# Building the layer-1 diagonal matrices on the Scalar engine instead of GpSimd, and merging the layer-0 top-two selection into one pass

A Trainium2 kernel in raw Bass, reviewed for correctness before it was run.

## The reference

~~~python
import numpy as np
import jax
import jax.numpy as jnp
def _softmax(x, axis=-1):
    return jax.nn.softmax(x, axis=axis)
def _gelu(x):
    return jax.nn.gelu(x, approximate=True)
def _silu(x):
    return jax.nn.silu(x)
def _sigmoid(x):
    return jax.nn.sigmoid(x)
def _layernorm(x, axis=-1, eps=1e-05):
    m = jnp.mean(x, axis=axis, keepdims=True)
    v = jnp.var(x, axis=axis, keepdims=True)
    return (x - m) / jnp.sqrt(v + eps)
def _scatter_add(tgt, idx, src, axis=0):
    return tgt.at[idx].add(src)
def _segment_sum(src, seg, n):
    return jax.ops.segment_sum(src, seg, n)
kernel_name = 'mk_seq_postln_d2_jaxref_r8_4fcd9f'
def setup_inputs(seed: int=0):
    np.random.seed(seed)
    _w = jnp.asarray
    def _L0_attn_setup():
        import jax, jax.numpy as jnp
        import numpy as np
        B, S, H = (8, 256, 128)
        key = jax.random.key(seed)
        k1, k2, k3 = jax.random.split(key, 3)
        x = jax.random.normal(k1, (B, S, H), dtype=jnp.float32)
        W_qkv = jax.random.normal(k2, (3 * H, H), dtype=jnp.float32) / np.sqrt(H)
        W_out = jax.random.normal(k3, (H, H), dtype=jnp.float32) / np.sqrt(H)
        return {'x': x, 'W_qkv': W_qkv, 'W_out': W_out}
    _L0_attn_in = _L0_attn_setup()
    def _L0_ffn_setup():
        import jax, jax.numpy as jnp
        import numpy as np
        D_MODEL = 128
        N_EXPERTS = 8
        TOP_K = 2
        HIDDEN = 4 * D_MODEL
        key = jax.random.key(seed)
        ks = jax.random.split(key, 6)
        B, S = (2, 256)
        x = jax.random.normal(ks[0], (B, S, D_MODEL), dtype=jnp.float32)
        shared_w1 = jax.random.normal(ks[1], (HIDDEN, D_MODEL), dtype=jnp.float32) * 0.02
        shared_w2 = jax.random.normal(ks[2], (D_MODEL, HIDDEN), dtype=jnp.float32) * 0.02
        experts_w1 = jax.random.normal(ks[3], (N_EXPERTS, HIDDEN, D_MODEL), dtype=jnp.float32) * 0.02
        experts_w2 = jax.random.normal(ks[4], (N_EXPERTS, D_MODEL, HIDDEN), dtype=jnp.float32) * 0.02
        gate_w = jax.random.normal(ks[5], (N_EXPERTS, D_MODEL), dtype=jnp.float32) * 0.02
        return {'x': x, 'shared_w1': shared_w1, 'shared_w2': shared_w2, 'experts_w1': experts_w1, 'experts_w2': experts_w2, 'gate_w': gate_w}
    _L0_ffn_in = _L0_ffn_setup()
    def _L1_attn_setup():
        import jax, jax.numpy as jnp
        import numpy as np
        D_MODEL, N_STATE, E_INNER, K_CONV, DT_RANK = (128, 16, 256, 4, 64)
        EPS = 1e-06
        def _silu(x):
            return x * jax.nn.sigmoid(x)
        def _rmsnorm(x, w):
            var = jnp.mean(x * x, axis=-1, keepdims=True)
            return x * jax.lax.rsqrt(var + EPS) * w
        def _causal_dwconv(x, conv_w):
            xc = jnp.swapaxes(x, 1, 2)
            xc = jnp.pad(xc, ((0, 0), (0, 0), (K_CONV - 1, 0)))
            y = jax.lax.conv_general_dilated(xc, conv_w, window_strides=(1,), padding='VALID', dimension_numbers=('NCL', 'OIL', 'NCL'), feature_group_count=E_INNER)
            return jnp.swapaxes(y, 1, 2)
        def _selective_scan(u, delta, A, Bm, Cm, Dp):
            def step(h, inp):
                d_t, B_t, C_t, u_t = inp
                dA = jnp.exp(d_t[..., None] * A)
                h = dA * h + (d_t * u_t)[..., None] * B_t[:, None, :]
                y = jnp.einsum('ben,bn->be', h, C_t)
                return (h, y)
            h0 = jnp.zeros((u.shape[0], E_INNER, N_STATE), u.dtype)
            xs = (jnp.swapaxes(delta, 0, 1), jnp.swapaxes(Bm, 0, 1), jnp.swapaxes(Cm, 0, 1), jnp.swapaxes(u, 0, 1))
            h_last, ys = jax.lax.scan(step, h0, xs)
            return (jnp.swapaxes(ys, 0, 1) + u * Dp, h_last)
        def _reference_tuple_inner(hidden_states, norm_w, W_in, conv_w, W_x, W_dt, b_dt, A_log, D_param, W_out):
            residual = hidden_states
            x = _rmsnorm(hidden_states, norm_w)
            xz = jnp.einsum('bld,de->ble', x, W_in)
            x_in, z = jnp.split(xz, 2, axis=-1)
            x_act = _silu(_causal_dwconv(x_in, conv_w))
            x_db = jnp.einsum('ble,er->blr', x_act, W_x)
            dt_lr = x_db[..., :DT_RANK]
            Bm = x_db[..., DT_RANK:DT_RANK + N_STATE]
            Cm = x_db[..., DT_RANK + N_STATE:]
            delta = jax.nn.softplus(jnp.einsum('blr,re->ble', dt_lr, W_dt) + b_dt)
            A = -jnp.exp(A_log)
            y, h_last = _selective_scan(x_act, delta, A, Bm, Cm, D_param)
            y = y * _silu(z)
            out = jnp.einsum('ble,ed->bld', y, W_out)
            return (residual + out, h_last)
        key = jax.random.key(seed)
        ks = jax.random.split(key, 8)
        B, L = (4, 128)
        hidden_states = jax.random.normal(ks[0], (B, L, D_MODEL), jnp.float32)
        norm_w = jnp.ones((D_MODEL,), jnp.float32)
        W_in = jax.random.normal(ks[1], (D_MODEL, 2 * E_INNER), jnp.float32) * D_MODEL ** (-0.5)
        conv_w = jax.random.normal(ks[2], (E_INNER, 1, K_CONV), jnp.float32) * K_CONV ** (-0.5)
        W_x = jax.random.normal(ks[3], (E_INNER, DT_RANK + 2 * N_STATE), jnp.float32) * E_INNER ** (-0.5)
        W_dt = jax.random.normal(ks[4], (DT_RANK, E_INNER), jnp.float32) * DT_RANK ** (-0.5)
        dt = jnp.exp(jax.random.uniform(ks[5], (E_INNER,)) * (np.log(0.1) - np.log(0.001)) + np.log(0.001))
        b_dt = dt + jnp.log(-jnp.expm1(-dt))
        A_log = jnp.log(jnp.broadcast_to(jnp.arange(1, N_STATE + 1, dtype=jnp.float32), (E_INNER, N_STATE)))
        D_param = jnp.ones((E_INNER,), jnp.float32)
        W_out = jax.random.normal(ks[6], (E_INNER, D_MODEL), jnp.float32) * E_INNER ** (-0.5)
        return {'hidden_states': hidden_states, 'norm_w': norm_w, 'W_in': W_in, 'conv_w': conv_w, 'W_x': W_x, 'W_dt': W_dt, 'b_dt': b_dt, 'A_log': A_log, 'D_param': D_param, 'W_out': W_out}
    _L1_attn_in = _L1_attn_setup()
    def _L1_ffn_setup():
        import jax, jax.numpy as jnp
        import numpy as np
        B, S, D = (4, 256, 128)
        E, F, TOP_K = (8, 512, 2)
        key = jax.random.key(seed)
        ks = jax.random.split(key, 8)
        sc_d = 1.0 / np.sqrt(D)
        sc_f = 1.0 / np.sqrt(F)
        return {'hidden_states': jax.random.normal(ks[0], (B, S, D), jnp.float32), 'w_router': jax.random.normal(ks[1], (D, E), jnp.float32) * sc_d, 'w_gate': jax.random.normal(ks[2], (E, D, F), jnp.float32) * sc_d, 'w_up': jax.random.normal(ks[3], (E, D, F), jnp.float32) * sc_d, 'w_down': jax.random.normal(ks[4], (E, F, D), jnp.float32) * sc_f, 'ws_gate': jax.random.normal(ks[5], (D, F), jnp.float32) * sc_d, 'ws_up': jax.random.normal(ks[6], (D, F), jnp.float32) * sc_d, 'ws_down': jax.random.normal(ks[7], (F, D), jnp.float32) * sc_f}
    _L1_ffn_in = _L1_ffn_setup()
    _d = {'L0_attn_x': _L0_attn_in['x'], 'L0_attn_W_qkv': _L0_attn_in['W_qkv'], 'L0_attn_W_out': _L0_attn_in['W_out'], 'L0_ffn_shared_w1': _L0_ffn_in['shared_w1'], 'L0_ffn_shared_w2': _L0_ffn_in['shared_w2'], 'L0_ffn_experts_w1': _L0_ffn_in['experts_w1'], 'L0_ffn_experts_w2': _L0_ffn_in['experts_w2'], 'L0_ffn_gate_w': _L0_ffn_in['gate_w'], 'L1_attn_norm_w': _L1_attn_in['norm_w'], 'L1_attn_W_in': _L1_attn_in['W_in'], 'L1_attn_conv_w': _L1_attn_in['conv_w'], 'L1_attn_W_x': _L1_attn_in['W_x'], 'L1_attn_W_dt': _L1_attn_in['W_dt'], 'L1_attn_b_dt': _L1_attn_in['b_dt'], 'L1_attn_A_log': _L1_attn_in['A_log'], 'L1_attn_D_param': _L1_attn_in['D_param'], 'L1_attn_W_out': _L1_attn_in['W_out'], 'L1_ffn_w_router': _L1_ffn_in['w_router'], 'L1_ffn_w_gate': _L1_ffn_in['w_gate'], 'L1_ffn_w_up': _L1_ffn_in['w_up'], 'L1_ffn_w_down': _L1_ffn_in['w_down'], 'L1_ffn_ws_gate': _L1_ffn_in['ws_gate'], 'L1_ffn_ws_up': _L1_ffn_in['ws_up'], 'L1_ffn_ws_down': _L1_ffn_in['ws_down']}
    _x0 = _d['L0_attn_x']
    _d['L0_attn_x'] = jax.random.normal(jax.random.fold_in(jax.random.key(seed), 1), (4, 512, 128), dtype=_x0.dtype)
    del _x0
    return _d
def reference(L0_attn_x, L0_attn_W_qkv, L0_attn_W_out, L0_ffn_shared_w1, L0_ffn_shared_w2, L0_ffn_experts_w1, L0_ffn_experts_w2, L0_ffn_gate_w, L1_attn_norm_w, L1_attn_W_in, L1_attn_conv_w, L1_attn_W_x, L1_attn_W_dt, L1_attn_b_dt, L1_attn_A_log, L1_attn_D_param, L1_attn_W_out, L1_ffn_w_router, L1_ffn_w_gate, L1_ffn_w_up, L1_ffn_w_down, L1_ffn_ws_gate, L1_ffn_ws_up, L1_ffn_ws_down):
    def _L0_attn_ref(x, W_qkv, W_out):
        import jax, jax.numpy as jnp
        import numpy as np
        B, S, H = (8, 256, 128)
        h = x.shape[-1]
        scale = 1.0 / np.sqrt(h).astype(np.float32)
        y = jnp.einsum('bsh,oh->bso', x, W_qkv).reshape(*x.shape, 3)
        q, k, v = (y[..., 0], y[..., 1], y[..., 2])
        scores = jnp.einsum('bqh,bkh->bqk', q, k) * scale
        attn = jax.nn.softmax(scores, axis=-1)
        ctx = jnp.einsum('bqk,bkh->bqh', attn, v)
        out = jnp.einsum('bsh,oh->bso', ctx, W_out)
        return out
    def _L0_ffn_ref(x, shared_w1, shared_w2, experts_w1, experts_w2, gate_w):
        import jax, jax.numpy as jnp
        import numpy as np
        D_MODEL = 128
        N_EXPERTS = 8
        TOP_K = 2
        HIDDEN = 4 * D_MODEL
        B, S, D = x.shape
        T = B * S
        x_flat = x.reshape(T, D)
        shared = jnp.einsum('td,dh->th', x_flat, shared_w1.T)
        shared = jnp.einsum('th,hd->td', jax.nn.silu(shared), shared_w2.T)
        gate_logits = x_flat @ gate_w.T
        top_k_gates, top_k_idx = jax.lax.top_k(gate_logits, TOP_K)
        top_k_gates = jax.nn.softmax(top_k_gates, axis=1)
        gates = jnp.zeros((T, N_EXPERTS), dtype=x.dtype)
        gates = gates.at[jnp.arange(T)[:, None], top_k_idx].set(top_k_gates)
        h = jnp.einsum('td,ehd->teh', x_flat, experts_w1)
        expert_out = jnp.einsum('teh,edh->ted', jax.nn.silu(h), experts_w2)
        selected = jnp.einsum('ted,te->td', expert_out, gates)
        return (shared + selected).reshape(B, S, D)
    def _L1_attn_ref(hidden_states, norm_w, W_in, conv_w, W_x, W_dt, b_dt, A_log, D_param, W_out):
        import jax, jax.numpy as jnp
        import numpy as np
        D_MODEL, N_STATE, E_INNER, K_CONV, DT_RANK = (128, 16, 256, 4, 64)
        EPS = 1e-06
        def _silu(x):
            return x * jax.nn.sigmoid(x)
        def _rmsnorm(x, w):
            var = jnp.mean(x * x, axis=-1, keepdims=True)
            return x * jax.lax.rsqrt(var + EPS) * w
        def _causal_dwconv(x, conv_w):
            xc = jnp.swapaxes(x, 1, 2)
            xc = jnp.pad(xc, ((0, 0), (0, 0), (K_CONV - 1, 0)))
            y = jax.lax.conv_general_dilated(xc, conv_w, window_strides=(1,), padding='VALID', dimension_numbers=('NCL', 'OIL', 'NCL'), feature_group_count=E_INNER)
            return jnp.swapaxes(y, 1, 2)
        def _selective_scan(u, delta, A, Bm, Cm, Dp):
            def step(h, inp):
                d_t, B_t, C_t, u_t = inp
                dA = jnp.exp(d_t[..., None] * A)
                h = dA * h + (d_t * u_t)[..., None] * B_t[:, None, :]
                y = jnp.einsum('ben,bn->be', h, C_t)
                return (h, y)
            h0 = jnp.zeros((u.shape[0], E_INNER, N_STATE), u.dtype)
            xs = (jnp.swapaxes(delta, 0, 1), jnp.swapaxes(Bm, 0, 1), jnp.swapaxes(Cm, 0, 1), jnp.swapaxes(u, 0, 1))
            h_last, ys = jax.lax.scan(step, h0, xs)
            return (jnp.swapaxes(ys, 0, 1) + u * Dp, h_last)
        def _reference_tuple_inner(hidden_states, norm_w, W_in, conv_w, W_x, W_dt, b_dt, A_log, D_param, W_out):
            residual = hidden_states
            x = _rmsnorm(hidden_states, norm_w)
            xz = jnp.einsum('bld,de->ble', x, W_in)
            x_in, z = jnp.split(xz, 2, axis=-1)
            x_act = _silu(_causal_dwconv(x_in, conv_w))
            x_db = jnp.einsum('ble,er->blr', x_act, W_x)
            dt_lr = x_db[..., :DT_RANK]
            Bm = x_db[..., DT_RANK:DT_RANK + N_STATE]
            Cm = x_db[..., DT_RANK + N_STATE:]
            delta = jax.nn.softplus(jnp.einsum('blr,re->ble', dt_lr, W_dt) + b_dt)
            A = -jnp.exp(A_log)
            y, h_last = _selective_scan(x_act, delta, A, Bm, Cm, D_param)
            y = y * _silu(z)
            out = jnp.einsum('ble,ed->bld', y, W_out)
            return (residual + out, h_last)
        return _reference_tuple_inner(hidden_states, norm_w, W_in, conv_w, W_x, W_dt, b_dt, A_log, D_param, W_out)[0]
    def _L1_ffn_ref(hidden_states, w_router, w_gate, w_up, w_down, ws_gate, ws_up, ws_down):
        import jax, jax.numpy as jnp
        import numpy as np
        B, S, D = (4, 256, 128)
        E, F, TOP_K = (8, 512, 2)
        b, s, d = hidden_states.shape
        x = hidden_states.reshape(-1, d)
        T = x.shape[0]
        num_experts = w_gate.shape[0]
        logits = x @ w_router
        probs = jax.nn.softmax(logits, axis=-1)
        top_w, top_i = jax.lax.top_k(probs, TOP_K)
        mult = top_w / (top_w.sum(axis=-1, keepdims=True) + 1e-08)
        w_full = jnp.zeros((T, num_experts), dtype=x.dtype).at[jnp.arange(T)[:, None], top_i].set(mult)
        out = jnp.zeros_like(x)
        for e in range(num_experts):
            h = jax.nn.silu(x @ w_gate[e]) * (x @ w_up[e])
            out = out + w_full[:, e:e + 1] * (h @ w_down[e])
        hs = jax.nn.silu(x @ ws_gate) * (x @ ws_up)
        out = out + hs @ ws_down
        return out.reshape(b, s, d)
    x = L0_attn_x
    x = _layernorm(x + _L0_attn_ref(x, L0_attn_W_qkv, L0_attn_W_out), axis=-1)
    x = _layernorm(x + _L0_ffn_ref(x, L0_ffn_shared_w1, L0_ffn_shared_w2, L0_ffn_experts_w1, L0_ffn_experts_w2, L0_ffn_gate_w), axis=-1)
    x = _layernorm(x + _L1_attn_ref(x, L1_attn_norm_w, L1_attn_W_in, L1_attn_conv_w, L1_attn_W_x, L1_attn_W_dt, L1_attn_b_dt, L1_attn_A_log, L1_attn_D_param, L1_attn_W_out), axis=-1)
    x = _layernorm(x + _L1_ffn_ref(x, L1_ffn_w_router, L1_ffn_w_gate, L1_ffn_w_up, L1_ffn_w_down, L1_ffn_ws_gate, L1_ffn_ws_up, L1_ffn_ws_down), axis=-1)
    return x
_drawn_inputs = setup_inputs
def setup_inputs(seed=0):
    import zlib
    import numpy as np
    out = dict(_drawn_inputs(seed))
    spreads = {'L1_attn_norm_w': (1.0, 0.2), 'L1_attn_D_param': (1.0, 0.2)}
    factors = {}
    for name, (base, spread) in spreads.items():
        noise = np.random.default_rng([zlib.crc32(name.encode()), seed]).standard_normal(out[name].shape)
        drawn = base * np.exp(spread * noise) if base else spread * noise
        out[name] = jnp.asarray(drawn.astype(out[name].dtype))
    for name, factor in factors.items():
        out[name] = (out[name] * factor).astype(out[name].dtype)
    return out
~~~

## The kernel before

This version passed the check below.

Parts that the change does not touch are left out, as marked.

~~~python
import numpy as np
import concourse.bass as bass
from concourse import mybir
from contextlib import ExitStack, contextmanager
F32 = mybir.dt.float32
BF16 = mybir.dt.bfloat16
I32 = mybir.dt.int32
U32 = mybir.dt.uint32
ALU = mybir.AluOpType
ACT = mybir.ActivationFunctionType
AXX = mybir.AxisListType.X
ds = bass.ds
P = 128
D = 128
NB = 4
S = 512
QT = S // P
T = NB * S
NT = T // P
NE = 8
HID = 512
HB = HID // P
ROUTED = (2 * T + NE * (P - 1)) // P
PAIRS = 2 * NT
RING = 8
BACK = 4 * T
EI = 256
EH = EI // P
NS = 16
KC = 4
DTR = 64
BC = 2 * NS
LN_EPS = 1e-5
RMS_EPS = 1e-6
SCALE = float(D) ** -0.5
NEVER = -3.0e38
class Steps:
    def __init__(self, eng, sem):
        self.eng, self.sem, self.n, self.marks = eng, sem, 0, 0
    def mark(self, ins):
        ins.then_inc(self.sem, 1)
        self.n = self.n + 1
        self.marks += 1
    def link(self, ins):
        self.mark(ins)
        self.eng.wait_ge(self.sem, self.n)
# ... lines 47 to 59 left out
def build(nc, a, out):
    ctx = ExitStack()
    with ctx:
        def sb(name, shape, dt=F32):
            return ctx.enter_context(nc.sbuf_tensor(name, shape, dt))
        def sem(name):
            return ctx.enter_context(nc.semaphore(name))
        xn_rows = nc.dram_tensor("xn_rows", (T, D), F32).ap()
        y_choice = nc.dram_tensor("y_choice", (2 * T, D), F32).ap()
        bc_rows = nc.dram_tensor("bc_rows", (NB * NS, 2 * S), F32).ap()
# ... lines 70 to 178 left out
        ps = ctx.enter_context(nc.psum_tensor("ps", [P, 8, 512], F32))
# ... lines 180 to 183 left out
        LOOSE = (0, 3)
# ... lines 185 to 251 left out
        GATE_AT = (1, 5, 8, 11)
# ... lines 253 to 259 left out
        def _(sp):
# ... lines 261 to 274 left out
            load_weights(ld_ss, (norm_w, "norm_w"), (w_in, "w_in"), (conv, "conv"), (b_dt, "b_dt"), (a_log, "a_log"), (d_par, "d_par"), (w_out, "w_out"))
            sp.dma_start(w_x[:, :, 0:DTR], a["w_dtl"]).then_inc(ld_ss, 16)
            sp.dma_start(w_x[:, :, DTR:DTR + BC], a["w_bc3"][:, :, 0:BC]).then_inc(ld_ss, 16)
            sp.dma_start(w_dt[0:DTR, :], a["w_dt"]).then_inc(ld_ss, 16)
            def keep_rows(l, b):
                sp.wait_ge(*normed_set[l].at(b + 1))
                sp.dma_start(xn_rows[ds(b * S, S), :].rearrange("(q p) d -> p q d", p=P),
                             x_seq(b) if l else normed[:, :, :]).then_inc(xs_stored[l].sem, 16)
            def moe(l):
                if l == 0:
# ... lines 285 to 298 left out
            def spread_rows(b):
# ... lines 300 to 304 left out
                for j in range(NS):
# ... lines 306 to 308 left out
                    if n >= 4:
                        sp.wait_ge(hc_set, n - 3)
                    sp.dma_start(bc_all[j % 4], bc_rows[n:n + 1, :].to_broadcast([P, 2 * S])).then_inc(bc_loaded[j % 4], 16)
            for b in range(NB):
                spread_rows(b)
# ... lines 314 to 320 left out
        def _(pe):
# ... lines 322 to 352 left out
            def score_rows(l, b):
                pe.wait_ge(*nT_set[l].at(b + 1))
                pe.wait_ge(qmT_set, min(b + 4, NB))
                if b > 0:
                    pe.wait_ge(*logits_set[l].at(b))
                for q in range(QT):
                    last = mm_(ps[:, 5, q * NE:(q + 1) * NE], nT_all[:, b * S + q * P:b * S + (q + 1) * P], gate[l][:, :],
                               start=True, stop=True)
                last.then_inc(logit_ps[l].sem, 1)
            def shared_up(l, b, blocks=range(HB)):
                pe.wait_ge(*nT_set[l].at(b + 1))
                for j in blocks:
                    n = b * HB + j
                    own = slice(NE * HID + j * P, NE * HID + (j + 1) * P)
                    if l == 0:
                        if b > 1:
                            pe.wait_ge(*sT_set[0].at(n - HB + 1))
                        mm_(bank(4 + j if b else j), w1[:, own], nT_all[:, b * S:(b + 1) * S], start=True, stop=True).then_inc(sh_ps[0].sem, 1)
                    else:
                        if n >= 2 * HB + 2:
# ... lines 373 to 386 left out
            def turn(b, q):
# ... lines 388 to 390 left out
                if q == 0 and b >= 2:
                    pe.wait_ge(*nT_set[0].at(b - 1))
                for k in range(QT):
                    last = tr(ps[:, 7, k * P:(k + 1) * P], probs[:, q, k * P:(k + 1) * P], ident[:, :])
# ... lines 395 to 442 left out
            def moe(l):
# ... lines 444 to 446 left out
                if l == 0:
                    pe.wait_ge(*logits_set[0].at(NB))
                def counts():
                    pe.wait_ge(*mask_set[l].at(1))
                    if l == 0:
                        pe.wait_ge(*sT_set[0].at(HB))
# ... lines 453 to 489 left out
                def step(i):
                    x, h, t, y = i + 2, i + 1, i, i - 1
                    if valid(x):
                        q = x % RING
                        pe.wait_ge(*xin_loaded[l][q].at((x // RING + 1) * 16))
                        wait_pos(pe, xT_set[l], x - 1 + l)
                        tr(bank(x_bank[l][x % 2], P), xin[q][:, 0:D], ident[:, :]).then_inc(x_ps[l].sem, 1)
                    if valid(h):
                        p = h % 2
# ... lines 499 to 522 left out
            moe(0)
            pe.wait_ge(ld_ss, 16 * 10)
            pe.wait_ge(diag_set, 2 + EH)
            pe.wait_ge(*yout_set[0].at(ROUTED))
            for k in range(2):
                mm_(bank(6 + k), ones[:, :], tap_diag[:, k * 512:(k + 1) * 512], start=True, stop=True)
            mm_(ps[0:DTR + 1, LOOSE[1], 0:EI], ones[:, 0:DTR + 1], bias_diag, start=True, stop=True).then_inc(taps_ps, 1)
            pe.wait_ge(*hT_set[0].at(ROUTED))
            shared_down(0, 2)
# ... lines 532 to 536 left out
            def turn_xn(x):
# ... lines 538 to 542 left out
                if x >= 3:
                    pe.wait_ge(*nT_set[1].at(x - 2))
                for q in range(QT):
                    last = tr(ps[:, LOOSE[0], q * P:(q + 1) * P], xn[:, q, :], ident[:, :])
# ... lines 547 to 576 left out
            def project_out(b):
                pe.wait_ge(yg_set, b + 1)
                pe.wait_ge(zs_set, min(b + 2, NB) * EH)
                if b > 0:
                    pe.wait_ge(*logits_set[1].at(b))
                for q in range(QT):
                    for h in range(EH):
# ... lines 584 to 586 left out
            def turn_normed(b):
                pe.wait_ge(*normed_set[1].at(b + 1))
                pe.wait_ge(zs_set, min(b + 3, NB) * EH)
                if b > 0:
                    pe.wait_ge(*nT_set[1].at(b))
                for q in range(QT):
                    last = tr(ps[:, LOOSE[0], q * P:(q + 1) * P], x_tile(b * QT + q), ident[:, :])
                last.then_inc(nT_ps[1].sem, 1)
            def route_out(b):
                pe.wait_ge(*nT_set[1].at(b + 1))
                pe.wait_ge(o_added, b + 1)
                for q in range(QT):
# ... lines 599 to 613 left out
            def shared_early(w, g):
                if w is wg:
                    if g == 0:
                        pe.wait_ge(ld_f1, 48)
                        pe.wait_ge(*nT_set[1].at(NB - 2))
                        pe.wait_ge(*logits_set[1].at(NB - 2))
                    else:
                        pe.wait_ge(wide_set, 2 * g)
# ... lines 622 to 625 left out
                for i in range(2):
                    b, j = divmod(2 * g + i, HB)
                    mm_(bank(LOOSE[i]), w[:, NE * HID + j * P:NE * HID + (j + 1) * P], nT_all[:, b * S:(b + 1) * S],
                        start=True, stop=True).then_inc(early_ps if w is wg else wide_ps, 1)
            def states(b):
                after, before = b > 0, b < NB - 1
# ... lines 632 to 687 left out
        def _(act):
            A = nc.scalar.activation
            steps = Steps(act, act_step)
            def cp(dst, src, **kw):
                return A(dst, src, ACT.Copy, **kw)
            act.wait_ge(w_ps, 1)
            cp(wqk[:, :], bank(5, P)).then_inc(w_set, 1)
            act.wait_ge(w_ps, 2)
            cp(wvo[:, :], bank(6, P)).then_inc(w_set, 1)
            def take_xbT(b):
                act.wait_ge(xbT_ps, b + 1)
                cp(xbT, bank(6)).then_inc(xbT_set, 1)
            def take_values(b):
                act.wait_ge(v_ps, b + 1)
                cp(v_all[:, ds(b * S, S)], bank(6)).then_inc(v_set, 1)
            def router(l, b, k=7):
                act.wait_ge(*nT_ps[l].at(b + 1))
                cp(nT_all[:, b * S:(b + 1) * S], bank(k)).then_inc(nT_set[l].sem, 1)
            def soften(b, q):
                act.wait_ge(nmax_set, b * QT + (q + 1))
                A(probs[:, q, :], bank(q), ACT.Exp, bias=nmx[:, q:q + 1], scale=SCALE,
                  accum_out=rs[:, q:q + 1]).then_inc(probs_set, 1)
            def attend(b):
                for q in range(QT):
                    act.wait_ge(pT_ps, b * QT + (q + 1))
                    cp(pT[q % 2], bank(7)).then_inc(pT_set, 1)
                    if b < NB - 1:
                        soften(b + 1, q)
# ... lines 716 to 723 left out
            for q in range(QT - 1):
                soften(0, q)
            take_xbT(1)
            soften(0, QT - 1)
            take_values(1)
            attend(0)
            act.dma_start(w1[:], a["w1"]).then_inc(ld_f0, 16)
            for b in range(1, NB - 1):
                attend(b)
            act.dma_start(w2[:], a["w2"]).then_inc(ld_f0, 16)
            attend(NB - 1)
            def shared_silu(l, b, blocks=range(HB)):
                for j in blocks:
                    n = b * HB + j
                    act.wait_ge(*sh_ps[l].at(n + 1 - 2 * HB * l))
                    if l == 0:
                        if b >= 2:
                            act.wait_ge(*sy_ps[0].at(b - 1))
                        A(sT[b % 2][:, j, :], bank(4 + j if b else j), ACT.Silu).then_inc(sT_set[0].sem, 1)
                    else:
                        if n >= 2 * HB + 2:
                            act.wait_ge(*sT_set[1].at(n - 1))
                        A(th[j % 2], bank(4 + j % 2), ACT.Silu)
                        cp(ga[j % 2], bank(6 + j % 2)).then_inc(gate_set[1].sem, 1)
            act.preload_act_table(ACT.Silu)
            shared_silu(0, 0, (0, 1, 2))
            router(0, NB - 1)
            shared_silu(0, 0, (3,))
            def moe(l):
                def exp_gaps():
                    act.wait_ge(*gap_set[l].at(1))
                    A(egap[:, :], gap[:, :], ACT.Exp).then_inc(egap_set[l].sem, 1)
                    if l:
                        act.wait_ge(*gap_set[l].at(2))
                        A(sc[:, :, :], l2[:, :, :], ACT.Exp).then_inc(egap_set[l].sem, 1)
                def step(i):
                    h, t, y = i + 1, i, i - 1
                    if valid(h):
                        p = h % 2
                        act.wait_ge(*h_ps[l].at(h + 1))
                        if l:
                            wait_pos(act, hs_set[l], h - 1)
                            A(th[p], bank(4 + p), ACT.Silu).then_inc(th_set[l].sem, 1)
                        else:
                            wait_pos(act, hT_ps[l], h - 1)
                            A(hs[p], bank(4 + p), ACT.Silu).then_inc(hs_set[l].sem, 1)
                    if valid(t):
                        p = i % 2
                        act.wait_ge(*hT_ps[l].at(t + 1))
                        wait_pos(act, y_ps[l], t - 1)
                        cp(hT[p], bank(2 + p)).then_inc(hT_set[l].sem, 1)
                    if valid(y):
                        q = y % RING
                        act.wait_ge(*y_ps[l].at(y + 1))
                        wait_pos(act, ys_sent[l][q], y // RING * 16)
                        cp(yout[q][:, :], bank(y_bank[l][y % 2], D)).then_inc(yout_set[l].sem, 1)
                if l == 0:
                    shared_silu(l, 1)
                    shared_silu(l, 2)
                exp_gaps()
                if l:
                    act.wait_ge(*sT_set[1].at(3 * HB))
                else:
                    shared_silu(l, 3)
                slot_steps(step)
            def last_norm(b):
                act.wait_ge(pull_set, b + 2)
                for t in range(b * QT, b * QT + QT):
                    last = A(x_tile(t), tile_of(base[1], t), ACT.Identity, bias=pull[:, t:t + 1], scale=inv2[:, 0, t:t + 1])
                last.then_inc(layer_out[1].sem, 1)
            moe(0)
            act.wait_ge(ld_ss, 16 * 10)
            A(a_neg[:, :], a_log[:, :], ACT.Exp).then_inc(a_set, 1)
            act.wait_ge(taps_ps, 1)
            cp(w_dt[DTR:DTR + 1, :], ps[DTR:DTR + 1, LOOSE[1], 0:EI]).then_inc(bias_set, 1)
            def scale_rows(x):
                if x == 0:
                    act.wait_ge(pull_set, 1)
                    for q in range(QT):
                        last = A(xn[:, q, :], tile_of(base[0], q), ACT.Identity, bias=pull[:, q:q + 1],
                                 scale=inv2[:, 1, q:q + 1])
                else:
                    act.wait_ge(rms_set, x)
                    act.wait_ge(*layer_out[0].at(x + 1))
                    act.wait_ge(xn_ps, x)
                    for q in range(QT):
                        last = A(xn[:, q, :], x_tile(x * QT + q), ACT.Copy, scale=rms[:, x * QT + q:x * QT + q + 1])
                last.then_inc(xn_set, 1)
            def take_xnT(x):
                act.wait_ge(xn_ps, x + 1)
                A(xnT[:, KC - 1:KC - 1 + S], bank(LOOSE[0]), ACT.Copy, scale=norm_w[:, 0:1]).then_inc(xnT_set, 1)
            def activate(x):
                for h in range(EH):
                    act.wait_ge(conv_ps, x * EH + (h + 1))
                    A(xa[:, h, :], bank(LOOSE[h]), ACT.Silu).then_inc(xa_set, 1)
            def activate_z(x, halves=range(EH)):
                for h in halves:
                    act.wait_ge(z_ps, x * EH + (h + 1))
                    if x >= 2:
                        act.wait_ge(yg_set, x - 1)
                    A(zs[x % 2][:, h, :], bank(LOOSE[h] if x > 0 else 6 + h), ACT.Silu).then_inc(zs_set, 1)
            def take_low(x):
                act.wait_ge(low_ps, x + 1)
                cp(dts[0:DTR, :], ps[0:DTR, LOOSE[0], :]).then_inc(dts_set, 1)
                if x > 0:
                    act.wait_ge(bc_stored, x * 32)
                cp(bc[DTR:DTR + BC, :], ps[DTR:DTR + BC, LOOSE[0], :]).then_inc(bc_set, 1)
            def soft_parts(x):
                act.wait_ge(dl_ps, x + 1)
# ... lines 833 to 837 left out
                if x == 0:
                    A(u2, u1, ACT.Exp, scale=-1.0).then_inc(exp_set, 1)
                else:
                    steps.link(A(u2, u1, ACT.Exp, scale=-1.0))
# ... lines 842 to 846 left out
            def soft_log(x):
# ... lines 848 to 850 left out
                else:
                    act.wait_ge(soft_one, x)
                A(u1 if x > 0 else u3, u1, ACT.Ln).then_inc(soft_ln, 1)
            def apply_norm(b):
                act.wait_ge(*rstd_set[1].at(b + 1))
# ... lines 856 to 859 left out
            def take_du(x):
                act.wait_ge(step_set, x)
                act.wait_ge(dbu_set, x * NS)
                cp(du, u1).then_inc(du_set, 1)
            def decay(n, j):
                if n >= 3:
# ... lines 866 to 876 left out
            def take_wide(g):
                if g > 0:
                    act.wait_ge(*sT_set[1].at(2 * g))
                for i in range(2):
                    act.wait_ge(wide_ps, 2 * g + i + 1)
                    cp(early_up[i], bank(LOOSE[i])).then_inc(wide_set, 1)
            def states(b):
                after, before = b > 0, b < NB - 1
# ... lines 885 to 936 left out
        def _(dve):
            V = nc.vector
# ... lines 939 to 943 left out
            def take_logits(l, b, k=5):
                dve.wait_ge(*logit_ps[l].at(b + 1))
                V.tensor_copy(logits[:].rearrange("p t e -> p (t e)")[:, ds(b * QT * NE, QT * NE)],
                              ps[:, k, 0:QT * NE]).then_inc(logits_set[l].sem, 1)
            def norm_stats(done):
                for q in range(QT):
# ... lines 950 to 955 left out
            NORM_STEPS = QT
# ... lines 957 to 962 left out
            def reuse(l, b):
                dve.wait_ge(*xs_stored[l].at(b * 16 + 16))
                dve.wait_ge(*kept[l].at(b + 1))
            def row_max(b):
                for q in range(QT):
                    dve.wait_ge(scores_ps, b * QT + (q + 1))
                    link(V.reduce_max(mx[:, q:q + 1], bank(q), AXX))
                    V.tensor_scalar(nmx[:, q:q + 1], mx[:, q:q + 1], -SCALE, None, ALU.mult).then_inc(nmax_set, 1)
            def attend(b):
                dve.wait_ge(probs_set, b * QT + QT)
# ... lines 973 to 983 left out
                dve.wait_ge(ctx_added, b + 1)
                norm_stats(lambda ins: ins.then_inc(stats_set[0].sem, 1))
                if b > 0:
                    take_logits(0, b - 1)
# ... lines 988 to 999 left out
            take_qm(1)
            dve.wait_ge(ld_x, 16)
            for b in range(NB):
                attend(b)
            EARLY = NT - QT
            def top_two(t0, t1, done=link):
                n = t1 - t0
                own = slice(t0, t1)
                def over_e(ap):
                    return ap.unsqueeze(2).to_broadcast([P, n, NE])
                src = logits
                for k in range(2):
                    link(V.reduce_max(mm[k][:, own], src[:, own, :], AXX))
                    link(V.tensor_tensor(eq[:, own, :], src[:, own, :], over_e(mm[k][:, own]), ALU.is_equal))
                    link(V.tensor_tensor(sc[:, own, :], eq[:, own, :], rank8[:, :].unsqueeze(1).to_broadcast([P, n, NE]), ALU.mult))
                    link(V.reduce_max(ms[k][:, own], sc[:, own, :], AXX))
                    link(V.tensor_tensor(oh[k][:, own, :], sc[:, own, :], over_e(ms[k][:, own]), ALU.is_equal))
                    if k == 0:
                        link(V.scalar_tensor_tensor(out=l2[:, own, :].rearrange("p t e -> p (t e)"),
                                                    in0=oh[0][:, own, :].rearrange("p t e -> p (t e)"), scalar=NEVER,
                                                    in1=logits[:, own, :].rearrange("p t e -> p (t e)"),
                                                    op0=ALU.mult, op1=ALU.add))
                        src = l2
                done(V.tensor_tensor(mask.rearrange("p e t -> p t e")[:, own, :], oh[0][:, own, :], oh[1][:, own, :], ALU.add))
            dve.wait_ge(*logits_set[0].at(NB - 1))
            top_two(0, EARLY)
            take_logits(0, NB - 1)
            def moe(l):
                tok_exp = [P, NT, NE]
                def over_e(ap):
                    return ap.unsqueeze(2).to_broadcast(tok_exp)
                def over_t(ap):
                    return ap.unsqueeze(1).to_broadcast(tok_exp)
                def routing():
                    dve.wait_ge(*logits_set[l].at(NB))
                    top_two(EARLY, NT, lambda ins: ins.then_inc(mask_set[l].sem, 1))
                    V.tensor_tensor(gap[:, :], mm[1][:, :], mm[0][:, :], ALU.subtract).then_inc(gap_set[l].sem, 1)
                    if l:
                        V.tensor_tensor(l2[:, :, :], logits[:, :, :], over_e(mm[0][:, :]),
                                        ALU.subtract).then_inc(gap_set[l].sem, 1)
                    dve.wait_ge(*count_ps[l].at(1))
                    flat = "p e t -> p (e t)"
                    link(V.tensor_tensor_scan(incl[:, :, :].rearrange(flat), carry[:, :, :].rearrange(flat), tiles_ps,
                                              0.0, ALU.mult, ALU.add))
                    link(V.tensor_scalar(cnt_i[:, :], incl[:, :, NT - 1], float(P - 1), None, ALU.add))
                    link(V.tensor_scalar(cnt_i[:, :], cnt_i[:, :], 7, None, ALU.arith_shift_right))
                    link(V.tensor_scalar(cnt[:, :], cnt_i[:, :], float(P), None, ALU.mult))
                    link(V.tensor_tensor_scan(ends[:, :], ones[:, 0:NE], cnt[:, :], 0.0, ALU.mult, ALU.add))
                    link(V.tensor_tensor(offs[:, :], ends[:, :], cnt[:, :], ALU.subtract))
                    link(V.tensor_tensor(incl[:, :, :].rearrange(flat), incl[:, :, :].rearrange(flat), tiles_ps, ALU.subtract))
                    V.tensor_tensor(pos[:, :, :], incl[:, :, :].rearrange("p e t -> p t e"),
                                    before_ps.rearrange("p (e t) -> p t e", e=NE), ALU.add).then_inc(counts_taken[l].sem, 1)
                    dve.wait_ge(*counts_taken[l].at(1))
                    link(V.tensor_tensor(pos[:, :, :], pos[:, :, :], over_t(offs[:, :]), ALU.add))
                    for k in range(2):
                        link(V.tensor_tensor(posk[:, :, :], pos[:, :, :], oh[k][:, :, :], ALU.mult))
                        link(V.reduce_sum(posf[:, k, :], posk[:, :, :], AXX))
                    link(V.tensor_copy(posi[:, :], posf[:, :, :].rearrange("p k t -> p (k t)")))
                    V.tensor_scalar(lane_i[:, :], posi[:, :], P - 1, None, ALU.bitwise_and)
                    link(V.tensor_scalar(slot_i[:, :], posi[:, :], 7, None, ALU.arith_shift_right))
                    V.tensor_copy(lane[:, :], lane_i[:, :])
                    link(V.tensor_copy(slot_of[:, :], slot_i[:, :]))
                    by_lane, by_slot = [P, PAIRS, P], [P, PAIRS, ROUTED]
                    link(V.tensor_tensor(slot_oh, slot_of[:, :].unsqueeze(2).to_broadcast(by_slot),
                                         count_up[:, 0:ROUTED].unsqueeze(1).to_broadcast(by_slot), ALU.is_equal))
                    V.tensor_tensor(marks[:, :, 0, :], slot_oh, group_no[:, :].unsqueeze(2).to_broadcast(by_slot), ALU.mult)
                    V.tensor_scalar(marks[:, :, 1, :], slot_oh, row_no[:, 0:1], None, ALU.mult)
                    if l:
                        dve.wait_ge(*sy_ps[1].at(2))
                    V.tensor_tensor(lane_oh, lane[:, :].unsqueeze(2).to_broadcast(by_lane),
                                    count_up[:, :].unsqueeze(1).to_broadcast(by_lane), ALU.is_equal).then_inc(onehot_set[l].sem, 1)
                    shp = [P, ROUTED, NE]
                    link(V.tensor_tensor(past[:, :, :], slot_row[:, :].unsqueeze(2).to_broadcast(shp),
# ... lines 1073 to 1125 left out
            def add_base(l, b):
                dve.wait_ge(*sy_ps[l].at(b + 1))
                dve.wait_ge(*(normed_set if l else kept)[l].at(b + 1))
                V.tensor_tensor(tiles(base[l][:, b * S:(b + 1) * S]), x_seq(b), tiles(bank(2 + b % 2)),
                                ALU.add).then_inc(base_set[l].sem, 1)
# ... lines 1131 to 1145 left out
            def variances(l, g):
# ... lines 1147 to 1149 left out
                V.tensor_scalar(spread[:, 1, own], v, 1.0 + RMS_EPS, RMS_EPS * LN_EPS, ALU.mult, ALU.add)
                V.tensor_scalar(spread[:, 0, own], v, LN_EPS, None, ALU.add).then_inc(var_set[l].sem, 1)
            def pull_mean(l, g):
                own = slice(g * QT, (g + 1) * QT)
# ... lines 1154 to 1175 left out
            V.tensor_tensor(w_conv[:, :, :], ps[:, 6:8, :].rearrange("p b (k e) -> p (b k) e", e=EI),
                            w_in[:, 0:EI].unsqueeze(1).to_broadcast([P, KC, EI]), ALU.mult).then_inc(taps_set, 1)
            def lost_part():
                dve.wait_ge(exp_set, 1)
                V.tensor_scalar(u1, u2, 1.0, None, ALU.add).then_inc(one_set, 1)
                dve.wait_ge(one_set, 1)
                link(V.scalar_tensor_tensor(out=u2, in0=u1, scalar=-1.0, in1=u2, op0=ALU.add, op1=ALU.subtract))
# ... lines 1183 to 1193 left out
            def add_residual(b):
# ... lines 1195 to 1199 left out
                dve.wait_ge(o_added, b + 1)
                norm_stats(lambda ins: ins.then_inc(stats_set[1].sem, 1))
            def state(n, j, between):
                dve.wait_ge(bc_loaded[j % 4], 16 * (n // 4 + 1))
# ... lines 1204 to 1253 left out
            add_residual(NB - 1)
            dve.wait_ge(*logits_set[1].at(NB - 1))
            top_two(0, EARLY)
            add_base(1, 0)
            take_logits(1, NB - 1, LOOSE[1])
            moe(1)
        @block.gpsimd
        def _(pool):
            G = nc.gpsimd
            steps = Steps(pool, pool_step)
            link = steps.link
            link(G.memset(ident[:, :], 0.0))
            G.affine_select(out=ident[:, :], in_=ident[:, :], compare_op=ALU.not_equal, fill=1.0, base=0,
                            pattern=[[-1, P]], channel_multiplier=1).then_inc(consts, 1)
            G.memset(ones[:, :], 1.0).then_inc(consts, 1)
            pool.wait_ge(consts, 2)
            G.affine_select(out=before[:, :], in_=ones[:, :], compare_op=ALU.is_gt, fill=0.0, base=0,
                            pattern=[[1, P]], channel_multiplier=-1).then_inc(consts, 1)
            link(G.memset(half[:, :, :], -0.5))
            link(G.memset(eps[:, 0, :], LN_EPS))
            G.memset(eps[:, 1, :], RMS_EPS).then_inc(consts, 1)
            pool.wait_ge(consts, 4)
            G.memset(dts[DTR:DTR + 1, :], 1.0).then_inc(consts, 1)
            pool.wait_ge(consts, 5)
            G.iota(rank8i[:, :], pattern=[[-1, NE]], base=NE, channel_multiplier=0).then_inc(consts, 1)
            G.iota(counti[:, :], pattern=[[1, P]], base=0, channel_multiplier=0).then_inc(consts, 1)
            G.iota(group_i[:, :], pattern=[[1, PAIRS]], base=0, channel_multiplier=0).then_inc(consts, 1)
            G.iota(row_i[:, :], pattern=[[1, 1]], base=1, channel_multiplier=1).then_inc(consts, 1)
            G.iota(slot_rowi[:, :], pattern=[[P, ROUTED]], base=0, channel_multiplier=0).then_inc(consts, 1)
            def diagonals():
                pool.wait_ge(ld_ss, 16 * 10)
                pool.wait_ge(*kept[0].at(NB))
                pool.wait_ge(*nT_set[0].at(NB))
                G.tensor_tensor(tap_diag.rearrange("p (k h e) -> p k h e", k=KC, h=EH),
                                ident[:, :].unsqueeze(1).unsqueeze(1).to_broadcast([P, KC, EH, P]),
                                conv[:, :, :].rearrange("p h k -> p k h").unsqueeze(3).to_broadcast([P, KC, EH, P]),
                                ALU.mult).then_inc(diag_set, 1)
                G.tensor_tensor(bias_diag.rearrange("p (h e) -> p h e", h=EH),
                                ident[:, :].unsqueeze(1).to_broadcast([P, EH, P]),
                                b_dt[:, :].unsqueeze(2).to_broadcast([P, EH, P]), ALU.mult).then_inc(diag_set, 1)
                for h in range(EH):
                    G.tensor_scalar(d_diag[h][:, :], ident[:, :], d_par[:, h:h + 1], None, ALU.mult)\
                        .then_inc(diag_set, 1)
            def inverse_std(l, b):
                pool.wait_ge(*stats_set[l].at(b + 1))
                link(G.tensor_tensor(mv[:, :, 1], mv[:, :, 1], eps[:, 0, 0:QT], ALU.add))
                pw = G.tensor_tensor(rstd[:, :], mv[:, :, 1], half[:, 0, 0:QT], ALU.pow)
                if l == 0:
                    pw.then_inc(rstd_set[l].sem, 1)
                else:
                    link(pw)
                    link(G.tensor_tensor(shift[:, :], mv[:, :, 0], rstd[:, :], ALU.mult))
                    G.tensor_scalar(shift[:, :], shift[:, :], -1.0, None, ALU.mult).then_inc(rstd_set[l].sem, 1)
            def inverse_group(l, g):
                own = slice(g * QT, (g + 1) * QT)
                pool.wait_ge(*var_set[l].at(g + 1))
                if l == 0 and g == 0:
                    G.tensor_tensor(inv2[:, 1, own], spread[:, 1, own], half[:, 1, own], ALU.pow).then_inc(first_inv, 1)
                some = slice(0, 1 if l or g == 0 else 2)
                G.tensor_tensor(inv2[:, some, own], spread[:, some, own], half[:, some, own], ALU.pow).then_inc(std_set[l].sem, 1)
            def shared_mult(b):
                for j in range(HB):
                    pool.wait_ge(*gate_set[1].at((b - 2) * HB + j + 1))
                    G.tensor_tensor(own_T[b][:, j, :], th[j % 2], ga[j % 2], ALU.mult).then_inc(sT_set[1].sem, 1)
            def mult_early(g):
                for i in range(2):
                    n = 2 * g + i
                    pool.wait_ge(wide_set, n + 1)
                    own = own_T[n // HB][:, n % HB, :]
                    G.tensor_tensor(own, own, early_up[i], ALU.mult).then_inc(sT_set[1].sem, 1)
            def norm_attention():
                def one(b):
                    inverse_std(0, b)
                    pool.wait_ge(*normed_set[0].at(b + 1))
                    G.tensor_copy(x_seq(b), normed[:, :, :]).then_inc(kept[0].sem, 1)
                one(0)
                with steps.loop(1, NB, 1) as b:
                    one(b)
            def step_size(x):
                pool.wait_ge(soft_one, x)
                link(G.tensor_tensor(u2, u2, u3, ALU.subtract))
                yield
                pool.wait_ge(soft_ln, x + 1)
                link(G.tensor_tensor(u2, u2, u1, ALU.add))
                yield
                pool.wait_ge(relu_set, x)
                G.tensor_tensor(delta[x % 2], delta[x % 2], u2, ALU.add).then_inc(delta_set, 1)
                yield
                pool.wait_ge(delta_set, x + 1)
                G.tensor_tensor(u1, delta[x % 2], xa, ALU.mult).then_inc(step_set, 1)
                yield
            def states(b):
                size = step_size(b + 1)
                for j in range(NS):
                    n = b * NS + j
                    pool.wait_ge(st_set, n + 1)
                    if n >= 4:
                        pool.wait_ge(y_sum, n - 3)
                    pool.wait_ge(bc_loaded[j % 4], 16 * (n // 4 + 1))
                    G.tensor_tensor(hc[j % 4], st[n % 3],
                                    bc_all[j % 4][:, S:2 * S].unsqueeze(1).to_broadcast([P, EH, S]), ALU.mult).then_inc(hc_set, 1)
                    if j == 4 and b > 0:
                        inverse_std(1, b - 1)
                    if j in (8, 10, 11, 12) and b < NB - 1:
                        next(size)
                    if b == NB - 1 and j - 2 in GATE_AT:
                        mult_early(GATE_AT.index(j - 2))
            def state_space():
                for g in range(NB):
                    inverse_group(0, g)
                for b in range(NB):
                    states(b)
                inverse_std(1, NB - 1)
            def moe(l):
                if l == 0:
                    diagonals()
                else:
                    shared_mult(2)
                pool.wait_ge(*idx_set[l].at(1))
                pool.wait_ge(*xs_stored[l].at(16 * NB))
                for i in range(ROUTED + RING):
                    if i < ROUTED:
                        if i >= RING:
                            pool.wait_ge(*x_ps[l].at(i - RING + 1))
                        G.indirect_dma_start(out=xin[i % RING][:, :], out_offset=None, in_=xn_rows,
                                             in_offset=bass.IndirectOffsetOnAxis(ap=source[:, i:i + 1], axis=0))\
                            .then_inc(xin_loaded[l][i % RING].sem, 16)
                    if i >= RING:
                        y = i - RING
                        pool.wait_ge(*yout_set[l].at(y + 1))
                        G.indirect_dma_start(out=y_choice, out_offset=bass.IndirectOffsetOnAxis(ap=dest[:, y:y + 1], axis=0),
                                             in_=yout[y % RING][:, :], in_offset=None, bounds_check=2 * T - 1,
                                             oob_is_err=False).then_inc(ys_sent[l][y % RING].sem, 16)
            norm_attention()
            moe(0)
            state_space()
            moe(1)
            pool.wait_ge(*sy_ps[1].at(1))
            shared_mult(3)
            for g in range(NB):
                inverse_group(1, g)
def kernel(**inputs):
# ... lines 1396 to 1401 left out
    put["woT"] = a["L0_attn_W_out"].T
    up = lambda w, shared: np.concatenate([w, shared[None]]).transpose(1, 0, 2).reshape(D, -1)
    down = lambda w, shared: (np.concatenate([w, shared[None]]).reshape(NE + 1, HB, P, D)
                              .transpose(2, 0, 1, 3).reshape(P, -1))
# ... lines 1406 to 1426 left out
    args = {k: nc.dram_tensor(f"in_{k}", v.shape, mybir.dt.from_np(v.dtype), kind="ExternalInput").ap()
            for k, v in put.items()}
    out = nc.dram_tensor("out", (T, D), F32, kind="ExternalOutput").ap()
# ... lines 1430 to 1433 left out
~~~

## The change

The diagonal matrices for the convolution taps, the dt bias and the D parameter move from GpSimd to the Scalar engine. There each 128-column block is a `Copy` of `ident` with a per-partition scale, issued between the shared-expert activations of blocks 1 and 2 in layer 0. This frees GpSimd to go straight to the layer-0 gathers. On the Vector engine the layer-0 top-two selection becomes one call over all 16 token tiles instead of an early call for 12 and a late call for 4, which saves a chain of small linked instructions.

~~~diff
--- before.py
+++ after.py
@@ -744,8 +744,18 @@
                         if n >= 2 * HB + 2:
                             act.wait_ge(*sT_set[1].at(n - 1))
                         A(th[j % 2], bank(4 + j % 2), ACT.Silu)
                         cp(ga[j % 2], bank(6 + j % 2)).then_inc(gate_set[1].sem, 1)
+            def diagonals():
+                act.wait_ge(ld_ss, 16 * 10)
+                for i, (tap, h) in enumerate((tap, h) for tap in range(KC) for h in range(EH)):
+                    last = cp(tap_diag[:, i * P:(i + 1) * P], ident[:, :], scale=conv[:, h, tap:tap + 1])
+                last.then_inc(diag_set, 1)
+                for h in range(EH):
+                    last = cp(bias_diag[:, h * P:(h + 1) * P], ident[:, :], scale=b_dt[:, h:h + 1])
+                last.then_inc(diag_set, 1)
+                for h in range(EH):
+                    cp(d_diag[h][:, :], ident[:, :], scale=d_par[:, h:h + 1]).then_inc(diag_set, 1)
             act.preload_act_table(ACT.Silu)
             shared_silu(0, 0, (0, 1, 2))
             router(0, NB - 1)
             shared_silu(0, 0, (3,))
@@ -778,8 +788,9 @@
                         wait_pos(act, ys_sent[l][q], y // RING * 16)
                         cp(yout[q][:, :], bank(y_bank[l][y % 2], D)).then_inc(yout_set[l].sem, 1)
                 if l == 0:
                     shared_silu(l, 1)
+                    diagonals()
                     shared_silu(l, 2)
                 exp_gaps()
                 if l:
                     act.wait_ge(*sT_set[1].at(3 * HB))
@@ -1020,10 +1031,8 @@
                                                     in1=logits[:, own, :].rearrange("p t e -> p (t e)"),
                                                     op0=ALU.mult, op1=ALU.add))
                         src = l2
                 done(V.tensor_tensor(mask.rearrange("p e t -> p t e")[:, own, :], oh[0][:, own, :], oh[1][:, own, :], ALU.add))
-            dve.wait_ge(*logits_set[0].at(NB - 1))
-            top_two(0, EARLY)
             take_logits(0, NB - 1)
             def moe(l):
                 tok_exp = [P, NT, NE]
                 def over_e(ap):
@@ -1031,9 +1040,9 @@
                 def over_t(ap):
                     return ap.unsqueeze(1).to_broadcast(tok_exp)
                 def routing():
                     dve.wait_ge(*logits_set[l].at(NB))
-                    top_two(EARLY, NT, lambda ins: ins.then_inc(mask_set[l].sem, 1))
+                    top_two(EARLY if l else 0, NT, lambda ins: ins.then_inc(mask_set[l].sem, 1))
                     V.tensor_tensor(gap[:, :], mm[1][:, :], mm[0][:, :], ALU.subtract).then_inc(gap_set[l].sem, 1)
                     if l:
                         V.tensor_tensor(l2[:, :, :], logits[:, :, :], over_e(mm[0][:, :]),
                                         ALU.subtract).then_inc(gap_set[l].sem, 1)
@@ -1279,22 +1288,8 @@
             G.iota(counti[:, :], pattern=[[1, P]], base=0, channel_multiplier=0).then_inc(consts, 1)
             G.iota(group_i[:, :], pattern=[[1, PAIRS]], base=0, channel_multiplier=0).then_inc(consts, 1)
             G.iota(row_i[:, :], pattern=[[1, 1]], base=1, channel_multiplier=1).then_inc(consts, 1)
             G.iota(slot_rowi[:, :], pattern=[[P, ROUTED]], base=0, channel_multiplier=0).then_inc(consts, 1)
-            def diagonals():
-                pool.wait_ge(ld_ss, 16 * 10)
-                pool.wait_ge(*kept[0].at(NB))
-                pool.wait_ge(*nT_set[0].at(NB))
-                G.tensor_tensor(tap_diag.rearrange("p (k h e) -> p k h e", k=KC, h=EH),
-                                ident[:, :].unsqueeze(1).unsqueeze(1).to_broadcast([P, KC, EH, P]),
-                                conv[:, :, :].rearrange("p h k -> p k h").unsqueeze(3).to_broadcast([P, KC, EH, P]),
-                                ALU.mult).then_inc(diag_set, 1)
-                G.tensor_tensor(bias_diag.rearrange("p (h e) -> p h e", h=EH),
-                                ident[:, :].unsqueeze(1).to_broadcast([P, EH, P]),
-                                b_dt[:, :].unsqueeze(2).to_broadcast([P, EH, P]), ALU.mult).then_inc(diag_set, 1)
-                for h in range(EH):
-                    G.tensor_scalar(d_diag[h][:, :], ident[:, :], d_par[:, h:h + 1], None, ALU.mult)\
-                        .then_inc(diag_set, 1)
             def inverse_std(l, b):
                 pool.wait_ge(*stats_set[l].at(b + 1))
                 link(G.tensor_tensor(mv[:, :, 1], mv[:, :, 1], eps[:, 0, 0:QT], ALU.add))
                 pw = G.tensor_tensor(rstd[:, :], mv[:, :, 1], half[:, 0, 0:QT], ALU.pow)
@@ -1364,12 +1359,12 @@
                 for b in range(NB):
                     states(b)
                 inverse_std(1, NB - 1)
             def moe(l):
-                if l == 0:
-                    diagonals()
+                if l:
+                    shared_mult(2)
                 else:
-                    shared_mult(2)
+                    pool.wait_ge(*kept[0].at(NB))
                 pool.wait_ge(*idx_set[l].at(1))
                 pool.wait_ge(*xs_stored[l].at(16 * NB))
                 for i in range(ROUTED + RING):
                     if i < ROUTED:
~~~

## The check

The check is the build for the chip, then a run in the instruction-level simulator with its race detector on. The run must end, and the outputs must be finite and agree with the reference within bounds. The ways it can end:

A. it passes
B. a data race: two accesses to the same memory (SBUF, PSUM or DRAM) that nothing orders, a PSUM bank conflict among them
C. a semaphore race: a wait that different increments can meet, or an increment or clear that is not ordered with a wait and can change what the wait sees
D. deadlock or hang: instructions wait on each other for ever, whether the build finds the cycle, the simulator stops, or the run times out
E. NaN or inf turns up in an output or on the way
F. wrong values: finite, but they differ from the reference by more than the check allows
G. a read of memory that was never written or still holds another tile's data, or an access out of bounds
H. the build refuses the kernel: no space, an operand or instruction that the hardware rules do not allow, or a check of the builder such as low-precision accumulation
I. the chip stops the program with an error

## The review, before the run

**Order of the diagonal buffers (least trusted).** `tap_diag` and `bias_diag` are used without `[:, :]`, so they are probably views of a larger buffer whose definition is not shown. The old GpSimd code waited for `ld_ss`, `kept[0].at(NB)` and `nT_set[0].at(NB)`. The new code waits only for `ld_ss`.
- `nT_set[0]`: the Scalar engine raises it itself in `router`. `router(0, NB - 1)` stands earlier in its stream and waits for `nT_ps[0].at(4)`. The Scalar engine is therefore behind the last transpose of `normed`, and behind the attention reads that PE issued before it.
- `kept[0]`: the Vector engine's `reuse` waits for the first three copies before `normed` is written again. Only GpSimd's copy of sequence 3 stays unordered with the new writes. That copy reads `normed` and writes `x_seq(3)`.
- `x_seq(3)` stays live for `add_base`, so it cannot share these bytes.
- If the views overlapped `normed`, the old code would already have raced with the row store in `keep_rows`, because `diagonals` ran before the `xs_stored` wait. The old version passed, so this overlap is very unlikely.
- Buffers used during routing or `moe(0)` are excluded the same way: the old writes were equally unordered with them.

**Readers of the diagonals.** PE waits for `diag_set, 2 + EH`, which is 4. The Scalar engine raises it once for the taps, once for the bias and twice for `d_diag`, also 4. Only the last of eight tap copies carries an increment. `scale_rows` and `last_norm` already use this form on the same engine. Later overwriters were ordered behind PE's reads, and still are.

**Inputs of the copies.** `ident` is ordered through PE, which used it before raising `nT_ps`. `conv`, `b_dt` and `d_par` are covered by the full count of ten loads, 160.

**Shapes and values.** `conv` is `p h k`, so `conv[:, h, tap:tap + 1]` is `[P, 1]`. Block `i = tap * EH + h` matches the old `(k h e)` layout. The eight blocks fill 1024 columns, which PE reads as two halves of 512. `ACT.Copy` with a pointer scale is already used in `take_xnT`. One times the value, or zero, gives the same numbers as the old product.

**Deadlock.** SP issues the `ld_ss` loads before it reaches `keep_rows`. The attention phase needs those row stores through `reuse`, so the loads are issued before the Scalar engine gets to `diagonals`. PE waits for `diag_set` only after `moe(0)`, and the Scalar engine writes the diagonals before its own slot steps. No cycle appears.

**GpSimd after the move.** It keeps `kept[0].at(NB)`, `idx_set` and `xs_stored`. The dropped `nT_set` wait is implied by `idx_set`: the indices follow routing, routing follows all logits, and `score_rows` waits for `nT_set`. GpSimd no longer reads any of the small weights.

**Top two.** For layer 0, `routing` waits for `logits_set[0].at(NB)` and then covers tiles 0 to 16. The mask is now one write with `mask_set`, and PE's count reads it after that wait. `mm`, `oh` and `l2` are linked before use. Layer 1 keeps its early call `top_two(0, EARLY)` and finishes with `EARLY` to `NT`. `Steps` counts in Python, so fewer links only lower later targets.

**PSUM.** `take_logits(0, NB - 1)` now runs sooner. PE still waits for `logits_set[0].at(NB)` at the start of `moe(0)`, before the later shared blocks reuse bank 5. The diagonals touch no PSUM.

**Numerics and initialisation.** All 16 logit tiles are written before selection. No formula changes.

Chances: A 0.87, B 0.06, C 0.01, D 0.02, E 0.005, F 0.015, G 0.01, H 0.01, I 0.00.
Forecast: A.

## The result

The version passed the check. It also gave the right result on a Trainium2 chip.

## An earlier try

An earlier version of this change failed with a data race:

~~~text
RaceCondition: Single-core race (core 0)
WRITE(rows) without proper synchronization with prior op READ(rows) which is Pool instruction #30, but this WRITE is only synchronized with Pool instructions through #29. The current op is SDMA packets on SWDGE queue 0 (qPoolDynamic) engines 0,1,2,3,4,5,6,7,8,9,10,11,12,13,14,15 (#4 on engine 0).
Prior Instruction I-8345 :  PL TensorCopy out=[dt.float32@x_all_set:R[Pool_tmp_8354][[2048, 128], [1, 512]]] in=[dt.float32@rows_set:[[1024, 128], [1, 512]]]  update:S[kept]++1
Current Instruction I-8374 :  PL DMACopy out=[dt.float32@rows_set:[[1024, 128], [1, 128]]] in=[dt.float32@xn_rows_set:[[128, 2048], [1, 128]], dt.uint32@source_set+4:[[39, 128], [1, 1]], R[Pool_last_index_8372]] queue=qPoolDynamic mode=Copy oob_is_err=True cce_op=AluOpType.bypass single_packet=False ant_dge_precooked=False  update:S[xin_loaded4]+=16
~~~

From that version to this one:

~~~diff
--- before.py
+++ after.py
@@ -1356,18 +1356,20 @@
             def state_space():
                 for g in range(NB):
                     inverse_group(0, g)
                 for b in range(NB):
                     states(b)
                 inverse_std(1, NB - 1)
             def moe(l):
                 if l:
                     shared_mult(2)
+                else:
+                    pool.wait_ge(*kept[0].at(NB))
                 pool.wait_ge(*idx_set[l].at(1))
                 pool.wait_ge(*xs_stored[l].at(16 * NB))
                 for i in range(ROUTED + RING):
                     if i < ROUTED:
                         if i >= RING:
                             pool.wait_ge(*x_ps[l].at(i - RING + 1))
                         G.indirect_dma_start(out=xin[i % RING][:, :], out_offset=None, in_=xn_rows,
                                              in_offset=bass.IndirectOffsetOnAxis(ap=source[:, i:i + 1], axis=0))\
                             .then_inc(xin_loaded[l][i % RING].sem, 16)
~~~

## Which parts matter

Each of these was run through the same check:

- the change without its part at lines 1035 to 1035 (from `top_two(EARLY, NT, lambda ins: ins.then_inc(mask_set[l].sem, 1))`) of the kernel before: read memory that it had not written, or went out of bounds ("RuntimeError: Attempt to read data for sbuf tensor mm1 (id: 57) accessed memory that's partially uninitialized")
- the change without its part at lines 1283 to 1296 (from `def diagonals():`) of the kernel before: passed the check

## Why

**The wait on GpSimd that outlived the moved code.** The old `diagonals` contained `pool.wait_ge(*kept[0].at(NB))`. Although it sat inside the diagonal code, it also protected the gathers that follow in `moe(0)`.

The earlier try moved the diagonals and dropped this wait. It failed with a race between Pool's `TensorCopy`, which reads `rows`, and an indirect DMA that writes `rows`. The copy updates `kept`, so it is `G.tensor_copy(x_seq(b), normed[:, :, :])`. Its source is the first 512 columns of `rows`.

The DMA reads `source_set+4` and updates `xin_loaded4`. That is `source[:, 4:5]`, so it is the gather of trip `i = 4` into `xin[4]`, and it covers the first 128 columns of `rows`. At least this ring slot shares bytes with `normed`.

Nothing else covers that read:
- `xs_stored` orders the row stores, not Pool's copy.
- `idx_set` follows from `normed` through PE, the Scalar engine and the Vector engine, and none of the printed lines on that path wait for the last copy.
- Before the gathers, `reuse` waits only for the first three copies, so that `normed` can be filled again.
- Pool's program order does not help either. The Trainium skill's GPSIMD Engine Reference says that completion releases whoever waits on the semaphore and does not hold back the next Pool instruction.

`kept` rises once in `one(0)` and once in each of three loop trips, so `.at(NB)` means all four copies are done. The printed difference between the earlier try and this version is that wait alone, so it decides.

**The diagonal writes themselves.** On the Scalar engine `diagonals` stands after `router(0, NB - 1)`. That call waits for the last transposes and raises `nT_set[0]` itself, which replaces the old `nT_set` wait. There is no `kept` wait here, and the run passed without one. The increments are one for taps, one for bias and two for `d_diag`. They meet PE's `diag_set, 2 + EH`, which is 4. The seven named loads plus three direct ones give the ten of `ld_ss, 16 * 10`. Block `i = tap * EH + h` keeps the old column layout. A lost increment would leave PE waiting (not run).

**The merged selection.** The early call `top_two(0, EARLY)` is gone for layer 0, so `routing` must start at tile 0: `top_two(EARLY if l else 0, NT, ...)`. The change without that part failed, reading `mm1` partially uninitialized. Tiles 0 to 11 were then never selected in layer 0, while `gap` reads all of `mm[1]`. Dropping the early call therefore needs the new start; the new start beside the old early call was not run. Layer 1 keeps its early call and its start at `EARLY`.

**Dead code.** Leaving the old GpSimd `def diagonals():` in place also passed. Nothing calls it any more, so its removal is only tidying.

**Not settled.** The layouts behind `tap_diag` and `bias_diag` are in lines left out, so which buffers they share, if any, is not known; the pass shows only that the check found no fault there. No run placed `diagonals` earlier on the Scalar engine, and none dropped its `ld_ss` wait. Nothing shown measures whether the kernel got faster.

## On a chip

This version also gave the right result on a Trainium2 chip, so the value question is answered for that run. A right result alone would not prove the ordering, because a missing wait can go unseen when timing is kind; for that the evidence is the race detector and the `kept` wait in the code.

## The review in hindsight

The forecast was right. The steps that carried it were the count of `diag_set` to 4, the `router(0, NB - 1)` argument for the lost `nT_set` wait, and the tile ranges of `top_two`.

There is one real flaw. The review analysed `kept[0]` only as a guard for the new diagonal writes. For GpSimd it said merely "It keeps `kept[0].at(NB)`, `idx_set` and `xs_stored`", without asking what that wait protects there. The earlier try shows that it was a line on which the pass depended: without it, the gather of trip 4 overwrites bytes that Pool's copy of `normed` may still read. The review gave its least trust to the diagonal buffers instead.

The sharing of `rows` between `normed` and `xin` is in lines left out, so it could not be read off. What could be seen is that the change writes a separate `else: pool.wait_ge(*kept[0].at(NB))` where no diagonal code remains. That asks which later access needs it. The review also did not say that dropping the early `top_two` depends on the new start at 0, though it checked both and found the ranges complete.

## What to carry to other kernels

When work moves from one engine to another, list every wait that leaves with it and ask what later instructions on the old engine relied on that wait. A wait written for one task can also order a following DMA against an earlier compute read on the same engine, and program order on GpSimd does not replace it. When a partial pass over an array is removed, check that the remaining pass covers the whole range that later instructions read.
